# A change to a kernel

A Trainium2 kernel in raw Bass. Each change is traced through the code before it is run; then its result is given, and at the end why.

## The inputs

From the reference program:

~~~python
kernel_name = 'mk_xattn_ffn_d2_seqx_r8_28faa9'
~~~

The reference program's inputs, by name, type and shape:

~~~text
x: float32 [4, 512, 128]
ctx_1024: float32 [4, 77, 128]
mask_BxSxS2_ik0: int32 [4, 512, 77]
L0_xattn_fm_w: float32 [8, 8]
L0_xattn_fm_b: float32 [8]
L0_xattn_fc_w: float32 [128, 256]
L0_xattn_fc_b: float32 [128]
L0_ffn_gate_W: float32 [128, 8]
L0_ffn_W1: float32 [8, 128, 64]
L0_ffn_b1: float32 [8, 64]
L0_ffn_W2: float32 [8, 64, 128]
L0_ffn_b2: float32 [8, 128]
L0_ffn_Ws1: float32 [128, 64]
L0_ffn_bs1: float32 [64]
L0_ffn_Ws2: float32 [64, 128]
L0_ffn_bs2: float32 [128]
L0_ffn_route_scale: float32 []
L1_xattn_Wq: float32 [128, 128]
L1_xattn_bq: float32 [128]
L1_xattn_Wk: float32 [128, 128]
L1_xattn_bk: float32 [128]
L1_xattn_Wv: float32 [128, 128]
L1_xattn_bv: float32 [128]
L1_xattn_Wo: float32 [128, 128]
L1_xattn_bo: float32 [128]
L1_ffn_gate_w: float32 [8, 128]
L1_ffn_gate_up_w: float32 [8, 1024, 128]
L1_ffn_down_w: float32 [8, 128, 512]
~~~

## The kernel

This version passes the check below. Parts that the changes do not touch are left out, as marked.

~~~python
from contextlib import ExitStack
import concourse.bass as bass
from concourse import mybir
F32 = mybir.dt.float32
F32R = mybir.dt.float32r
BF16 = mybir.dt.bfloat16
I32 = mybir.dt.int32
ALU = mybir.AluOpType
ACT = mybir.ActivationFunctionType
AX = mybir.AxisListType
P = 128
NB, SEQ, D = 4, 512, 128
NI = SEQ // P
KEYS = 77
HEADS, HD, FD = 16, 8, 16
GH = 4
NG = HEADS // GH
GK = GH * KEYS
R = P // GH
E0, H0 = 8, 64
E1, F1 = 8, 512
WR = 3
NT = NB * NI
# ... lines 24 to 31 left out
STEPS = NB * NG
# ... lines 33 to 41 left out
    return [(b, n), (b, n + 1)]
TURN_MAX = {NG - 1: 1, 2 * NG - 1: 2, 3 * NG - 2: 3}
# ... lines 44 to 49 stand in the diff
UNROLL = 8
PACK = 6
LOOP0 = 4
LOOP1 = LOOP0 + (NBLK - 1 - LOOP0) // UNROLL * UNROLL
def two_layer_kernel(nc, A, out):
    with ExitStack() as ctx:
        def sem(name):
            return ctx.enter_context(nc.semaphore(name))
        def sb(name, shape, dt=F32, at=ctx):
            return at.enter_context(nc.sbuf_tensor(name, shape, dt))
# ... lines 60 to 66 stand in the diff
        mv = sb("mv", [P, NB, NI, 2])
        rstd = sb("rstd", [P, NB, NI])
# ... lines 69 to 86 stand in the diff
        wT = pack2[:, D:4 * D].rearrange("p (n d) -> p n d", n=3)
        fcT = pack2[:, 4 * D:6 * D].rearrange("p (a d) -> p a d", a=2)
# ... lines 89 to 91 left out
        maskb = mask_i[:, :, :].bitcast(F32)
        keyA = sb("keyA", [P, NB * KEYS])
# ... lines 94 to 107 stand in the diff
        qh = sb("qh", [P, 2, NG, SEQ], F32R, at=l0)
        kst = sb("kst", [P, NG, NB * KEYS + P - KEYS], at=l0)
# ... lines 110 to 114 left out
        pack0 = sb("pack0", [P, P + 2 + GH], at=l0)
# ... lines 116 to 126 left out
        selGt = sb("selGt", [3 * E0, 3, 4 * P], BF16, at=l0)
        rec = sb("rec", [P, 2, NI, GH], at=l0)
        on = sb("on", [P, 2, NI, HEADS * FD], at=l0)
        onT = sb("onT", [P, NI, 2, P], at=l0)
        l0.close()
# ... lines 132 to 139 stand in the diff
        slots = ExitStack()
        b_hot = sb("b_hot", [P, CH * NT, NBLK], BF16, at=slots)
# ... lines 142 to 164 left out
        before = sb("before", [P, E1, E1])
# ... lines 166 to 194 left out
        XT2 = (0, 1, 7, 1)
        XT3 = (5, 5, 5, 1)
        UPT = (2, 3, 0)
        def load_sem(name):
            return sem("ld_" + name)
        ld_x = [load_sem(f"x{b}") for b in range(NB)]
        ld_l0, ld_ctx, ld_w, ld_small, ld_mask = (load_sem(n) for n in ("l0", "ctx", "w", "small", "mask"))
        ld_up = [load_sem(f"up{e}") for e in range(E1)]
        ld_dn = [load_sem(f"dn{e}") for e in range(E1)]
# ... lines 204 to 210 stand in the diff
        pe_fold, dve_fold = sem("pe_fold"), sem("dve_fold")
        dve_mv, dve_xn, pe_xT, xT_ready = sem("dve_mv"), sem("dve_xn"), sem("pe_xT"), sem("act_xT")
        pe_z, act_qs = sem("pe_z"), sem("act_qs")
        pe_max, dve_max, pe_nmT, act_mT = (sem(n) for n in ("pe_max", "dve_max", "pe_nmT", "act_mT"))
        shifted = [[sem(f"shifted{h}{g}") for g in range(NG)] for h in range(2)]
        pe_sc, act_ex, pe_av, act_oT, pe_T, dve_on, pe_onT, act_onT, pe_fc = (
            sem(n) for n in ("pe_sc", "act_ex", "pe_av", "act_oT", "pe_T", "dve_on", "pe_onT", "act_onT", "pe_fc"))
        dve_x = sem("dve_x")
        pe_lg, act_lg, dve_g, pe_gT, dve_gT, pe_G, pe_h, act_h, dve_hg, pe_y = (
            sem(n) for n in ("pe_lg", "act_lg", "dve_g", "pe_gT", "dve_gT", "pe_G", "pe_h", "act_h", "dve_hg", "pe_y"))
        pe_s1, dve_s1, act_s1, pe_pT, act_pT, pe_o1 = (sem(n) for n in ("pe_s1", "dve_s1", "act_s1", "pe_pT", "act_pT", "pe_o1"))
# ... lines 222 to 231 left out
        act_y, dve_y, dve_out = sem("act_y"), sem("dve_y"), sem("dve_out")
# ... lines 233 to 239 left out
        def col(name):
            return A[name].rearrange("(n a) -> n a", a=1)
# ... lines 242 to 248 stand in the diff
            sp.dma_start(x[:, 0, 2:4, :], x_dram[0][:, 2:4, :]).then_inc(ld_x[0], 16)
            sp.dma_start(pack0[:, :], A["pack0"]).then_inc(ld_l0, 16)
            sp.dma_start(ctxT[:, :], A["ctx_1024"]).then_inc(ld_ctx, 16)
            for b in range(1, NB):
# ... lines 253 to 264 stand in the diff
            for g in range(NG):
                sp.wait_ge(act_mT, g + 1)
                sp.dma_start(qs[FD:P:R, 0, g, :], mT0[:, g, :]).then_inc(shifted[0][g], 16)
            for b in range(1, NB):
                sp.wait_ge(act_mT, NG + b)
                for g in range(NG):
                    sp.dma_start(qs[FD:P:R, b, g, :], mT[GH * g:GH * g + GH, b % 2, :]).then_inc(shifted[b % 2][g], 16)
            sp.wait_ge(pe_fc, NB)
            sp.wait_ge(dve_on, STEPS)
            sp.wait_ge(act_onT, NB * NI)
# ... lines 275 to 291 left out
        def wide(ap, *shape):
            return ap.to_broadcast(list(shape))
        @block.gpsimd
        def _(g):
            link = [0]
            def ordered(ins):
                link[0] += 1
                ins.then_inc(pool_const, 1)
                g.wait_ge(pool_const, link[0])
            def band(t, pattern, mult, width, base=0):
                ordered(g.affine_select(out=t, in_=t, compare_op=ALU.is_ge, fill=0.0, base=base,
                                        pattern=pattern, channel_multiplier=mult))
                ordered(g.affine_select(out=t, in_=t, compare_op=ALU.is_ge, fill=0.0, base=width - 1 - base,
                                        pattern=[[-s, n] for s, n in pattern], channel_multiplier=-mult))
            def layernorm_rstd(k, b):
# ... lines 307 to 321 stand in the diff
            ordered(g.memset(neghalf[:, :], -0.5))
            g.memset(Vx[:, :, :], 0.0)
            g.memset(kst[:, :, NB * KEYS:], 0.0).then_inc(pool_zero, 1)
            def spread_keys(b, g0, g1):
                n = g1 - g0
                g.tensor_tensor(kb[:, b, g0:g1, :].bitcast(F32R).rearrange("p g (j k) -> p g j k", j=GH),
                                wide(kst[:, g0:g1, b * KEYS:(b + 1) * KEYS].unsqueeze(2), P, n, GH, KEYS),
                                wide(maskJ[:, :].unsqueeze(1).unsqueeze(3), P, n, GH, KEYS), ALU.mult).then_inc(pool_kb, 1)
# ... lines 330 to 346 left out
            spread_keys(2, 0, NG)
# ... lines 348 to 354 stand in the diff
                round_queries(3, q)
            for part in range(3):
                ordered(g.memset(selGt[:, part, :], 1.0))
# ... lines 358 to 370 stand in the diff
            layernorm_rstd(1, 0)
            layernorm_rstd(1, 1)
            g.wait_ge(dve_fold, 4)
            g.tensor_tensor(maskb[:, :, :].rearrange("p b (i k) -> p b i k", i=NI),
                            maskb[:, :, :].rearrange("p b (i k) -> p b i k", i=NI),
                            wide(keyc[:, :].rearrange("p (b i k) -> p b i k", b=NB, i=1), P, NB, NI, KEYS), ALU.add)\
# ... lines 377 to 386 stand in the diff
                if value is not None:
                    ordered(g.memset(t, value))
# ... lines 389 to 430 left out
        def _(v):
            link = [0]
            def step(ins):
                link[0] += 1
                ins.then_inc(dve_link, 1)
            def settle():
                v.wait_ge(dve_link, link[0])
            def layernorm_stats(b):
                for i in range(NI):
                    step(v.bn_stats(stats[:, b, i, :], x[:, b, i, :]))
                settle()
                for i in range(NI):
                    ins = v.bn_aggr(mv[:, b, i, :], stats[:, b, i, :])
                    if i < NI - 1:
                        step(ins)
                settle()
                ins.then_inc(dve_mv, 1)
            def layernorm_apply(k, b):
                v.wait_ge(pool_rstd, k * NB + b + 1)
                for i in range(NI):
                    v.tensor_scalar(xn[:, b, i, :], x[:, b, i, :], mv[:, b, i, 0:1], rstd[:, b, i:i + 1],
                                    ALU.subtract, ALU.mult).then_inc(dve_xn, 1)
            def first_best(t0, t1, src, best, onehot_):
# ... lines 454 to 466 left out
            def second_best(t0, t1):
                t = slice(t0, t1)
                step(v.scalar_tensor_tensor(out=r_a[:, t, :], in0=r_o1[:, t, :], scalar=-BIG, in1=r_s[:, t, :],
                                            op0=ALU.mult, op1=ALU.add))
                settle()
                first_best(t0, t1, r_a, 2, r_o2)
            def best_weights(t0, t1):
                m, t = r_m, slice(t0, t1)
                step(v.tensor_tensor(m[:, 4, t], m[:, 0, t], m[:, 2, t], ALU.add))
                settle()
                step(v.reciprocal(m[:, 5, t], m[:, 4, t]))
                settle()
                step(v.tensor_tensor(m[:, 0, t], m[:, 0, t], m[:, 5, t], ALU.mult))
                step(v.tensor_tensor(m[:, 2, t], m[:, 2, t], m[:, 5, t], ALU.mult))
                settle()
# ... lines 482 to 488 left out
            def normalise(G):
                b, g = divmod(G, NG)
                v.wait_ge(pe_T, G + 1)
                if b >= 2 and g == 0:
                    v.wait_ge(pe_onT, NI * (b - 1))
                o = bank[7].rearrange("p (i j r) -> p i j r", i=NI, j=GH)
                step(v.reciprocal(rec[:, G % 2, :, :], o[:, :, :, FD]))
                settle()
                v.tensor_tensor(on[:, b % 2, :, GH * FD * g:GH * FD * (g + 1)].rearrange("p i (j f) -> p i j f", j=GH),
                                o[:, :, :, 0:FD], wide(rec[:, G % 2, :, :].unsqueeze(3), P, NI, GH, FD),
                                ALU.mult).then_inc(dve_on, 1)
            def fold(n):
                v.wait_ge(pe_fold, n + 1)
                if n < 2:
                    v.tensor_scalar((KT, VT)[n][:, :], bank[4][:, 0:NB * KEYS], bqkv[:, 1 + n:2 + n], None, ALU.add).then_inc(dve_fold, 1)
# ... lines 504 to 510 stand in the diff
                step(v.tensor_scalar(r_s[:, t, :], r_s[:, t, :], 1.0, None, ALU.add))
                settle()
                step(v.reciprocal(r_s[:, t, :], r_s[:, t, :]))
                settle()
                step(v.tensor_scalar(r_s[:, t, :], r_s[:, t, :], route_scale[:, 0:1], None, ALU.mult))
                settle()
            def gate_parts(t0, t1):
                t, n = slice(t0, t1), t1 - t0
                step(v.tensor_tensor(r_o1[:, t, :], r_o1[:, t, :], wide(r_m[:, 0, t].unsqueeze(2), P, n, E0), ALU.mult))
                step(v.tensor_tensor(r_o2[:, t, :], r_o2[:, t, :], wide(r_m[:, 2, t].unsqueeze(2), P, n, E0), ALU.mult))
# ... lines 521 to 538 stand in the diff
            v.wait_ge(ld_l0, 16)
            v.tensor_tensor(bz[:, :], fmb, sgn, ALU.mult).then_inc(dve_bz, 1)
            v.wait_ge(ld_x[0], 32)
            layernorm_stats(0)
            layernorm_apply(0, 0)
            for b in range(1, 3):
                v.wait_ge(ld_x[b], 16)
                layernorm_stats(b)
            for n in range(NI):
                max_of(0, n)
# ... lines 549 to 555 stand in the diff
                if G >= 2:
                    normalise(G - 2)
# ... lines 558 to 560 left out
                if G == 1:
                    v.wait_ge(ld_x[NB - 1], 16)
                    layernorm_stats(NB - 1)
                if g == 0 and b + 2 < NB:
# ... lines 565 to 620 stand in the diff
                if b >= 2:
# ... lines 622 to 628 left out
                v.scalar_tensor_tensor(out=s, in0=wide(scm[:, b % 2, :].unsqueeze(2), P, NI, KEYS), scalar=-BIG / 2,
                                       in1=s, op0=ALU.max, op1=ALU.subtract).then_inc(dve_s1, 1)
            def low_weights(e):
                for c in range(2):
# ... lines 633 to 635 left out
                    v.tensor_tensor(uplo[:, cols], bank[UPT[c]], uphi[:, cols].bitcast(F32), ALU.subtract).then_inc(dve_upT, 1)
            def attention1_out(b):
                v.wait_ge(pe_o1, b + 1)
# ... lines 639 to 648 stand in the diff
                settle()
                v.wait_ge(dve_x, 2 * NB + b + 1)
# ... lines 651 to 791 left out
        def _(s):
            def copy_xT(k, b, src):
                s.wait_ge(pe_xT, k * NB + b + 1)
                s.activation(xnT[:, b, :], src, ACT.Copy).then_inc(xT_ready, 1)
# ... lines 796 to 808 left out
            def copy_mT0(g):
                s.wait_ge(pe_nmT, g + 1)
                s.activation(mT0[:, g, :], bank[7][0:GH, :], ACT.Copy, scale=-1.0).then_inc(act_mT, 1)
            def copy_mT(b):
                s.wait_ge(pe_nmT, NG + b)
                s.activation(mT[:, b % 2, :], bank[4][0:HEADS, :], ACT.Copy, scale=-1.0).then_inc(act_mT, 1)
            def copy_oT(G):
                s.wait_ge(pe_av, G + 1)
                if G >= 2:
                    s.wait_ge(pe_T, G - 1)
                s.activation(oT[:, G % 2, :], bank[6], ACT.Copy).then_inc(act_oT, 1)
# ... lines 820 to 826 stand in the diff
            keys(NG - 1)
# ... lines 828 to 837 left out
            def gate_exp(part, t0, t1):
                s.wait_ge(pe_lg, part + 1)
# ... lines 840 to 846 stand in the diff
                    queries(b + 2, 0, 2)
# ... lines 848 to 850 left out
                if G < STEPS:
                    for h in range(2):
# ... lines 853 to 858 left out
                        s.activation(ex[0:KEYS, p % RING, :, :], ps[0:KEYS, 2 * h:2 * h + 2, :], ACT.Exp, scale=SCALE).then_inc(act_ex, 1)
# ... lines 860 to 867 left out
                if G in TURN_XN:
# ... lines 869 to 898 stand in the diff
                    s.wait_ge(pe_upT, 3 * e + c + 1)
                    cols = slice((2 * e + c) * SEQ, (2 * e + c + 1) * SEQ)
                    dst = uphi[:, cols] if c < 2 else dnT[:, e * F1:(e + 1) * F1]
                    s.activation(dst, bank[UPT[c]], ACT.Copy).then_inc(act_upT, 1)
# ... lines 903 to 961 left out
        def _(pe):
            def mm(out_, lhsT, rhs, start=True, stop=True):
                return pe.matmul(out_, lhsT, rhs, start=start, stop=stop, skip_group_check=True)
            def transpose_xn(k, b, dst):
                for i in range(NI):
                    pe.wait_ge(dve_xn, (k * NB + b) * NI + i + 1)
                    ins = pe.transpose(dst[:, i * P:(i + 1) * P], xn[:, b, i, :], ident[:, :])
                ins.then_inc(pe_xT, 1)
# ... lines 970 to 1027 left out
            def values(G):
                b, g = divmod(G, NG)
                pe.wait_ge(act_ex, 2 * G + 2)
                if g == 0:
                    pe.wait_ge(act_vx, b + 1)
                if G >= 1:
                    pe.wait_ge(act_oT, G)
                for j in range(GH):
                    ins = mm(bank[6][R * j:R * j + R, :], Vx[:, b, g * P + R * j:g * P + R * j + R],
                             ex[:, (2 * G + j // 2) % RING, j % 2, :])
                ins.then_inc(pe_av, 1)
            def turn_values(G):
                b, g = divmod(G + 2, NG)
                pe.wait_ge(act_oT, G + 1)
                if G >= 1:
                    pe.wait_ge(dve_on, G)
                if G + 1 in TURN_KEYS:
                    pe.wait_ge(act_vx, TURN_KEYS[G + 1] + 1)
                if G + 1 in TURN_XN:
                    pe.wait_ge(xT_ready, TURN_XN[G + 1] + 1)
                if b >= 1 and g == 3:
# ... lines 1049 to 1055 stand in the diff
                ins.then_inc(pe_T, 1)
            def turn_on(b, pair, dst):
                for i in range(2):
                    for a in range(2):
                        at = (2 * i + a) * P
                        ins = pe.transpose(dst[:, at:at + P], on[:, b % 2, 2 * pair + i, a * P:(a + 1) * P], ident[:, :])
# ... lines 1062 to 1071 stand in the diff
                pe.wait_ge(xT_ready, NB + b + 1)
                for i in range(NI):
                    at = (b * NI + i) * E0
                    ins = mm(dst[:, at:at + E0], xnT[:, b, i * P:(i + 1) * P], gate0)
                if last:
                    ins.then_inc(pe_lg, 1)
            def fold(n):
# ... lines 1079 to 1117 left out
                max_job(0, n)
# ... lines 1119 to 1125 stand in the diff
                    queries(b + 2)
                elif G < STEPS:
# ... lines 1128 to 1130 left out
                if G == 0:
                    for n in range(14, HEADS):
# ... lines 1133 to 1141 stand in the diff
                if G in TURN_MAX:
                    turn_max(TURN_MAX[G])
# ... lines 1144 to 1147 left out
                if G in TURN_KEYS:
                    pe.wait_ge(dve_on, G - 1)
                    turn_keys(TURN_KEYS[G], bank[7])
                if G in TURN_XN:
                    if G == 1:
                        pe.wait_ge(act_mT, NG)
                    else:
                        pe.wait_ge(dve_on, G - 1)
                    transpose_xn(0, TURN_XN[G], bank[7])
                if 1 <= b < NB and g >= 2:
                    pe.wait_ge(dve_on, G - 1)
                    turn_on(b - 1, g - 2, bank[7])
                if b >= 2 and g == 0:
                    pe.wait_ge(dve_on, G - 1)
# ... lines 1162 to 1253 stand in the diff
                    pe.wait_ge(dve_s1, b - 1)
                for i in range(NI):
# ... lines 1256 to 1258 left out
            def turn_weights(e):
                pe.wait_ge(ld_up[e], 16)
                pe.wait_ge(ld_dn[e], 16)
                if e == 0:
                    pe.wait_ge(xT_ready, 2 * NB + 1)
# ... lines 1264 to 1301 left out
            def expert_logits(b):
                pe.wait_ge(xT_ready, 3 * NB + b + 1)
                for i in range(NI):
                    at = (b * NI + i) * E1
# ... lines 1306 to 1422 left out
            down(last - 2, last % 2, e[-3])
# ... lines 1424 to 1431 stand in the diff
    pack0 = _np.zeros((NG, GH, HD, P + 2 + GH), _np.float32)
# ... lines 1433 to 1435 left out
    pack0 = pack0.reshape(P, P + 2 + GH)
# ... lines 1437 to 1444 left out
    pack1 = _np.concatenate([
        a["L0_ffn_W1"].transpose(1, 0, 2).reshape(D, E0 * H0), a["L0_ffn_Ws1"], a["L0_ffn_gate_W"],
        a["L0_ffn_W2"].reshape(4, P, D).transpose(1, 0, 2).reshape(P, 4 * D), a["L0_ffn_b1"].reshape(4, P).T], axis=1)
    pack2 = _np.concatenate([
# ... lines 1449 to 1455 stand in the diff
    from concourse import mybir as _mybir
# ... lines 1457 to 1473 left out
~~~

## The check

Each version is built for the chip and then run in the instruction-level simulator with its race detector on. The run must end, and the outputs must be finite and agree with the reference within bounds. A version can fail by a data race, a semaphore race, a deadlock, NaN or inf, wrong values, a read of memory that it has not written, or a refusal by the build. The simulator fills memory that was never written with NaN and refuses most reads of bytes that still belong to an earlier tile.

## Change 1, to the kernel above

~~~diff
--- before.py
+++ after.py
@@ -44,6 +44,9 @@
 TURN_KEYS = {2: 1, NG: 2, 2 * NG + 1: 3}
 TURN_XN = {1: 2, NG + 1: 3}
 EARLY = 2
+GR = 32
+FC_ROW = 3 * E0 + 1
+BR = 3 * GR
 HOT_DVE = 27
 VAL_DVE = 8
 XR = 4
@@ -60,7 +63,6 @@
         ps = ctx.enter_context(nc.psum_tensor("ps", [P, 8, 512], F32))
         bank = [ps[:, i, :] for i in range(8)]
         x = sb("x", [P, NB, NI, D])
-        xb = sb("xb", [P, NB, NI, D])
         xn = sb("xn", [P, NB, NI, D])
         xnT = sb("xnT", [P, NB, SEQ])
         stats = sb("stats", [P, NB, NI, 6])
@@ -69,18 +71,20 @@
         ident = sb("ident", [P, P])
         identb = sb("identb", [P, P], BF16)
         neghalf = sb("neghalf", [P, NI])
-        biases = sb("biases", [P, 3, D])
+        bo = sb("bo", [P, D])
         pack1 = sb("pack1", [P, E0 * H0 + H0 + E0 + 4 * D + 4])
         W1 = pack1[:, 0:E0 * H0]
         Ws1 = pack1[:, E0 * H0:E0 * H0 + H0]
         gate0 = pack1[:, E0 * H0 + H0:E0 * H0 + H0 + E0]
         W2 = pack1[:, E0 * H0 + H0 + E0:E0 * H0 + H0 + E0 + 4 * D].rearrange("p (c d) -> p c d", c=4)
         b1 = pack1[:, E0 * H0 + H0 + E0 + 4 * D:E0 * H0 + H0 + E0 + 4 * D + 4]
-        Ws2 = sb("Ws2", [H0, D])
-        bs1 = sb("bs1", [H0, 1])
-        b2 = sb("b2", [3 * E0, D])
-        b2s = sb("b2s", [3 * E0, 3, D], BF16)
-        b2r = sb("b2r", [3 * E0, D])
+        Ws2 = sb("Ws2", [P, D])
+        bs1 = sb("bs1", [P, 1])
+        b2 = sb("b2", [BR, D])
+        b2p = sb("b2p", [BR, 3, D], BF16)
+        b2s = sb("b2s", [BR, D], BF16)
+        b2r = sb("b2r", [BR, D])
+        onecol = sb("onecol", [BR, 1], BF16)
         route_scale = sb("route_scale", [P, 1])
         pack2 = sb("pack2", [P, 6 * D + E1 + 3])
         wq = pack2[:, 0:D]
@@ -94,14 +98,14 @@
         keyc = sb("keyc", [P, NB * KEYS])
         Vo = sb("Vo", [KEYS, NB, D + 1])
         iota8 = sb("iota8", [P, NT, E0])
-        selG = sb("selG", [3 * E0, 4, P], BF16)
+        selG = sb("selG", [BR, 4, P], BF16)
         r_s = sb("r_s", [P, NT, E0])
         r_a = sb("r_a", [P, NT, E0])
         r_b = sb("r_b", [P, NT, E0])
         r_o1 = sb("r_o1", [P, NT, E0])
         r_o2 = sb("r_o2", [P, NT, E0])
         r_m = sb("r_m", [P, 6, NT])
-        g3 = sb("g3", [P, NT, 3, E0], BF16)
+        g3 = sb("g3", [P, NT, 3, GR], BF16)
         g3r = sb("g3r", [P, NT, E0])
         l0 = ExitStack()
         qs = sb("qs", [P, NB, NG, SEQ], at=l0)
@@ -132,8 +136,8 @@
         mlp = ExitStack()
         hraw = sb("hraw", [P, 2, SEQ], at=mlp)
         hg = sb("hg", [P, 2, 4, SEQ], at=mlp)
-        hs = sb("hs", [H0, 2, SEQ], at=mlp)
-        gT3 = sb("gT3", [3 * E0, NB, SEQ], BF16, at=mlp)
+        hs = sb("hs", [P, 2, SEQ // 2], at=mlp)
+        gT3 = sb("gT3", [BR, NB, SEQ], BF16, at=mlp)
         mlp.close()
         r_hot = sb("r_hot", [P, CH * NT, P], BF16)
         b_val = sb("b_val", [P, CH * NT, 2, NBLK], BF16)
@@ -204,7 +208,7 @@
         stored = sem("stored")
         pool_ident, pool_const, pool_moe, pool_mask, pool_pad, pool_kb = (
             sem("pool_" + n) for n in ("ident", "const", "moe", "mask", "pad", "kb"))
-        pool_xb, pool_rstd = sem("pool_xb"), sem("pool_rstd")
+        pool_rstd, pool_bias = sem("pool_rstd"), sem("pool_bias")
         dve_zero, pool_zero, pool_qh = sem("dve_zero"), sem("pool_zero"), sem("pool_qh")
         dve_link = sem("dve_link")
         dve_bz, pe_kz, act_kst, pe_vt, act_vx = (sem(n) for n in ("dve_bz", "pe_kz", "act_kst", "pe_vt", "act_vx"))
@@ -242,7 +246,7 @@
         def everywhere(name, n=P):
             return A[name].partition_broadcast(n)
         block = ctx.enter_context(nc.Block())
-        N_SMALL = 10
+        N_SMALL = 8
         @block.sync
         def _(sp):
             sp.dma_start(x[:, 0, 0:2, :], x_dram[0][:, 0:2, :]).then_inc(ld_x[0], 16)
@@ -253,12 +257,11 @@
                 sp.dma_start(x[:, b, :, :], x_dram[b]).then_inc(ld_x[b], 16)
             sp.dma_start(pack1[:, :], A["pack1"]).then_inc(ld_small, 16)
             sp.dma_start(pack2[:, :], A["pack2"]).then_inc(ld_w, 16)
-            for n, name in enumerate(("L0_xattn_fc_b", "L0_ffn_bs2", "L1_xattn_bo")):
-                sp.dma_start(biases[:, n, :], everywhere(name)).then_inc(ld_small, 16)
-            sp.dma_start(Ws2[:, :], A["L0_ffn_Ws2"]).then_inc(ld_small, 16)
-            sp.dma_start(bs1[:, :], col("L0_ffn_bs1")).then_inc(ld_small, 16)
-            for t in range(3):
-                sp.dma_start(b2[E0 * t:E0 * t + E0, :], A["L0_ffn_b2"]).then_inc(ld_small, 16)
+            sp.dma_start(bo[:, :], everywhere("L1_xattn_bo")).then_inc(ld_small, 16)
+            for u in range(2):
+                sp.dma_start(Ws2[u * H0:u * H0 + H0, :], A["L0_ffn_Ws2"]).then_inc(ld_small, 16)
+                sp.dma_start(bs1[u * H0:u * H0 + H0, :], col("L0_ffn_bs1")).then_inc(ld_small, 16)
+            sp.dma_start(b2[:, :], A["pack3"]).then_inc(ld_small, 16)
             sp.dma_start(route_scale[:, :], A["L0_ffn_route_scale"].partition_broadcast(P)).then_inc(ld_small, 16)
             for b in range(NB):
                 sp.dma_start(mask_i[:, b, :].rearrange("p (i k) -> p i k", i=NI), mask_dram[b]).then_inc(ld_mask, 16)
@@ -307,15 +310,6 @@
                 g.wait_ge(dve_mv, k * NB + b + 1)
                 ordered(g.tensor_scalar(rstd[:, b, :], mv[:, b, :, 1], EPS, None, ALU.add))
                 g.tensor_tensor(rstd[:, b, :], rstd[:, b, :], neghalf[:, :], ALU.pow).then_inc(pool_rstd, 1)
-            def add_bias(k):
-                for b in range(NB):
-                    if k == 0:
-                        g.wait_ge(ld_x[b], 16)
-                        g.wait_ge(ld_small, 16 * N_SMALL)
-                    else:
-                        g.wait_ge(dve_x, (k - 1) * NB + b + 1)
-                    g.tensor_tensor(xb[:, b, :, :], x[:, b, :, :], wide(biases[:, k:k + 1, :], P, NI, D), ALU.add)\
-                        .then_inc(pool_xb, 1)
             ordered(g.memset(ident[:, :], 1.0))
             band(ident[:, :], [[-1, P]], 1, 1)
             g.tensor_copy(identb[:, :], ident[:, :]).then_inc(pool_ident, 1)
@@ -348,7 +342,6 @@
             for q in range(NG):
                 round_queries(2, q)
             spread_keys(3, 0, NG)
-            add_bias(0)
             ordered(g.iota(iota8[:, :, :], pattern=[[0, NT], [-1, E0]], base=E0, channel_multiplier=0,
                            allow_small_or_imprecise_dtypes=True))
             for q in range(NG):
@@ -358,13 +351,22 @@
                 band(selGt[:, part, :], [[1, 4 * P]], -H0, H0, base=H0 * E0 * part)
             ordered(g.tensor_tensor(selGt[:, 0, :], selGt[:, 0, :], selGt[:, 1, :], ALU.add))
             ordered(g.tensor_tensor(selGt[:, 0, :], selGt[:, 0, :], selGt[:, 2, :], ALU.add))
-            ordered(g.tensor_copy(selG[:, :, :].rearrange("q c r -> q (c r)"), selGt[:, 0, :]))
+            ordered(g.memset(selG[:, :, :], 0.0))
+            ordered(g.tensor_copy(selG[0:3 * E0, :, :].rearrange("q c r -> q (c r)"), selGt[:, 0, :]))
+            ordered(g.memset(g3[:, :, :, :], 0.0))
+            ordered(g.memset(g3[:, :, :, 3 * E0:3 * E0 + 1], 1.0))
             g.wait_ge(ld_small, 16 * N_SMALL)
-            ordered(g.tensor_copy(b2s[:, 0, :], b2[:, :]))
-            ordered(g.tensor_tensor(b2r[:, :], b2[:, :], b2s[:, 0, :], ALU.subtract))
-            ordered(g.tensor_copy(b2s[:, 1, :], b2r[:, :]))
-            ordered(g.tensor_tensor(b2r[:, :], b2r[:, :], b2s[:, 1, :], ALU.subtract))
-            ordered(g.tensor_copy(b2s[:, 2, :], b2r[:, :]))
+            ordered(g.tensor_copy(b2p[:, 0, :], b2[:, :]))
+            ordered(g.tensor_tensor(b2r[:, :], b2[:, :], b2p[:, 0, :], ALU.subtract))
+            ordered(g.tensor_copy(b2p[:, 1, :], b2r[:, :]))
+            ordered(g.tensor_tensor(b2r[:, :], b2r[:, :], b2p[:, 1, :], ALU.subtract))
+            ordered(g.tensor_copy(b2p[:, 2, :], b2r[:, :]))
+            for t in range(3):
+                ordered(g.tensor_copy(b2s[GR * t:GR * t + GR, :], b2p[GR * t:GR * t + GR, t, :]))
+            ordered(g.tensor_tensor(onecol[:, :], identb[0:BR, FC_ROW:FC_ROW + 1],
+                                    identb[0:BR, GR + FC_ROW:GR + FC_ROW + 1], ALU.add))
+            g.tensor_tensor(onecol[:, :], onecol[:, :], identb[0:BR, 2 * GR + FC_ROW:2 * GR + FC_ROW + 1], ALU.add)\
+                .then_inc(pool_bias, 1)
             g.wait_ge(ld_mask, 16 * NB)
             ordered(g.tensor_scalar(maskb[:, :, :], mask_i[:, :, :], 0.0, -BIG, ALU.is_equal, ALU.mult))
             g.memset(Vo[:, :, D:D + 1], 1.0).then_inc(pool_moe, 1)
@@ -377,10 +379,8 @@
                 .then_inc(pool_mask, 1)
             for b in range(2, NB):
                 layernorm_rstd(1, b)
-            add_bias(1)
             for b in range(NB):
                 layernorm_rstd(2, b)
-            add_bias(2)
             for b in range(NB):
                 layernorm_rstd(3, b)
             def const(t, value=None, **iota):
@@ -504,7 +504,9 @@
                 elif n < 4:
                     v.tensor_copy((keyA, keyc)[n - 2][:, :], bank[4][:, 0:NB * KEYS]).then_inc(dve_fold, 1)
                 else:
-                    v.tensor_copy(Vo[:, :, 0:D], bank[4][0:KEYS, :].rearrange("k (b d) -> k b d", b=NB)).then_inc(dve_fold, 1)
+                    v.wait_ge(ld_small, 16 * N_SMALL)
+                    v.tensor_tensor(Vo[:, :, 0:D], bank[4][0:KEYS, :].rearrange("k (b d) -> k b d", b=NB),
+                                    wide(bo[0:KEYS, :].unsqueeze(1), KEYS, NB, D), ALU.add).then_inc(dve_fold, 1)
             def gate_scores(part, t0, t1):
                 t = slice(t0, t1)
                 v.wait_ge(act_lg, part + 1)
@@ -521,18 +523,20 @@
                 settle()
                 step(v.tensor_tensor(g3r[:, t, :], r_o1[:, t, :], r_o2[:, t, :], ALU.add))
                 settle()
-                step(v.tensor_copy(g3[:, t, 0, :], g3r[:, t, :]))
-                settle()
-                step(v.tensor_tensor(g3r[:, t, :], g3r[:, t, :], g3[:, t, 0, :], ALU.subtract))
-                settle()
-                step(v.tensor_copy(g3[:, t, 1, :], g3r[:, t, :]))
-                settle()
-                v.tensor_tensor(g3[:, t, 2, :], g3r[:, t, :], g3[:, t, 1, :], ALU.subtract).then_inc(dve_g, 1)
+                v.wait_ge(pool_moe, 1)
+                step(v.tensor_copy(g3[:, t, 0, 0:E0], g3r[:, t, :]))
+                settle()
+                step(v.tensor_tensor(g3r[:, t, :], g3r[:, t, :], g3[:, t, 0, 0:E0], ALU.subtract))
+                settle()
+                step(v.tensor_copy(g3[:, t, 0, E0:2 * E0], g3r[:, t, :]))
+                settle()
+                step(v.tensor_tensor(g3[:, t, 0, 2 * E0:3 * E0], g3r[:, t, :], g3[:, t, 0, E0:2 * E0], ALU.subtract))
+                settle()
+                v.tensor_copy(g3[:, t, 1:3, 0:3 * E0], wide(g3[:, t, 0:1, 0:3 * E0], P, n, 2, 3 * E0)).then_inc(dve_g, 1)
             def attention_out(b):
                 v.wait_ge(pe_fc, b + 1)
-                v.wait_ge(pool_xb, b + 1)
-                v.tensor_tensor(x[:, b, :, :].rearrange("p i d -> p (i d)"), bank[7 if b < NB - 1 else 0],
-                                xb[:, b, :, :].rearrange("p i d -> p (i d)"), ALU.add).then_inc(dve_x, 1)
+                v.tensor_tensor(x[:, b, :, :].rearrange("p i d -> p (i d)"), bank[0 if b == NB - 2 else 7],
+                                x[:, b, :, :].rearrange("p i d -> p (i d)"), ALU.add).then_inc(dve_x, 1)
                 v.wait_ge(dve_x, b + 1)
                 layernorm_stats(b)
             v.memset(ex[P // 2:P, 0:RING // 2, :, :], 0.0).then_inc(dve_zero, 1)
@@ -549,7 +553,7 @@
             layernorm_apply(0, 1)
             for n in range(NI, HEADS):
                 max_of(0, n)
-            for G in range(STEPS + 2):
+            for G in range(STEPS):
                 b, g = divmod(G, NG)
                 for job in maxima(G, 0):
                     max_of(*job)
@@ -565,56 +569,73 @@
                     layernorm_apply(0, b + 2)
                 if b == NB - 1:
                     fold(g)
-                if G == STEPS:
-                    fold(NG)
-                if b >= 2 and g == 0:
+                if b >= 2 and g == 0 and G < STEPS:
                     attention_out(b - 2)
-                if b >= 2 and g == 1:
+                if b >= 2 and g == 1 and G < STEPS:
                     layernorm_apply(1, b - 2)
-                if G in (STEPS - 2, STEPS):
-                    e = (G - STEPS + 2) // 2
-                    gate_scores(e, e * NI, (e + 1) * NI)
-                    first_best(e * NI, (e + 1) * NI, r_s, 0, r_o1)
-                if G in (STEPS - 1, STEPS + 1):
-                    e = (G - STEPS + 1) // 2
-                    second_best(e * NI, (e + 1) * NI)
-                    best_weights(e * NI, (e + 1) * NI)
-                    gate_parts(e * NI, (e + 1) * NI)
+                if G == STEPS - 3:
+                    gate_scores(0, 0, NI)
+                    first_best(0, NI, r_s, 0, r_o1)
+                if G == STEPS - 2:
+                    second_best(0, NI)
+                    best_weights(0, NI)
+                if G == STEPS - 1:
+                    gate_parts(0, NI)
             def copy_gates(b):
                 v.wait_ge(pe_gT, b + 1)
-                v.tensor_copy(gT3[:, b, :], bank[7].bitcast(BF16)[0:3 * E0, 0:SEQ]).then_inc(dve_gT, 1)
-            for b in range(NB + 1):
-                if b == 1:
-                    layernorm_apply(1, NB - 1)
-                if b < NB:
-                    if b != EARLY:
-                        copy_gates(b)
-                    if b >= 2:
-                        v.wait_ge(pe_y, b - 1)
-                    for c in range(4):
-                        n = 4 * b + c
-                        v.wait_ge(act_h, 5 * b + c + 1)
-                        v.wait_ge(pe_G, n + 1)
-                        v.tensor_tensor(hg[:, b % 2, c, :], hraw[:, n % 2, :], bank[3 + n % 2], ALU.mult).then_inc(dve_hg, 1)
-                        if b == 0 and c == 2:
-                            attention_out(NB - 1)
-                    if b == 1:
-                        tiles = (EARLY * NI, NT)
-                        gate_scores(EARLY, *tiles)
-                        first_best(*tiles, r_s, 0, r_o1)
-                        second_best(*tiles)
-                        best_weights(*tiles)
-                        gate_parts(*tiles)
-                        copy_gates(EARLY)
-                if b >= 1:
-                    v.wait_ge(pe_y, b)
-                    v.wait_ge(pool_xb, NB + b)
-                    v.tensor_tensor(x[:, b - 1, :, :].rearrange("p i d -> p (i d)"), bank[5 + (b - 1) % 2],
-                                    xb[:, b - 1, :, :].rearrange("p i d -> p (i d)"), ALU.add).then_inc(dve_x, 1)
-                    v.wait_ge(dve_x, NB + b)
-                    layernorm_stats(b - 1)
-                if b >= 2:
-                    layernorm_apply(2, b - 2)
+                v.tensor_copy(gT3[:, b, :], bank[7 if b else 5].bitcast(BF16)[0:BR, 0:SEQ]).then_inc(dve_gT, 1)
+            def gated(b, c):
+                n = 4 * b + c
+                if c == 0 and b >= 2:
+                    v.wait_ge(pe_y, b - 1)
+                v.wait_ge(act_h, 5 * b + c + 1)
+                v.wait_ge(pe_G, n + 1)
+                v.tensor_tensor(hg[:, b % 2, c, :], hraw[:, n % 2, :], bank[3 + n % 2], ALU.mult).then_inc(dve_hg, 1)
+            def moe_out(b):
+                v.wait_ge(pe_y, b + 1)
+                v.tensor_tensor(x[:, b, :, :].rearrange("p i d -> p (i d)"), bank[5 + b % 2],
+                                x[:, b, :, :].rearrange("p i d -> p (i d)"), ALU.add).then_inc(dve_x, 1)
+                v.wait_ge(dve_x, NB + b + 1)
+                layernorm_stats(b)
+            normalise(STEPS - 2)
+            copy_gates(0)
+            fold(NG)
+            normalise(STEPS - 1)
+            gated(0, 0)
+            gated(0, 1)
+            attention_out(2)
+            gated(0, 2)
+            gated(0, 3)
+            layernorm_apply(1, 2)
+            gate_scores(1, NI, 2 * NI)
+            first_best(NI, 2 * NI, r_s, 0, r_o1)
+            attention_out(3)
+            second_best(NI, 2 * NI)
+            best_weights(NI, 2 * NI)
+            gate_parts(NI, 2 * NI)
+            layernorm_apply(1, 3)
+            copy_gates(1)
+            for c in range(4):
+                gated(1, c)
+            late = (EARLY * NI, NT)
+            gate_scores(EARLY, *late)
+            first_best(*late, r_s, 0, r_o1)
+            second_best(*late)
+            best_weights(*late)
+            gate_parts(*late)
+            copy_gates(2)
+            moe_out(0)
+            for c in range(4):
+                gated(2, c)
+            moe_out(1)
+            layernorm_apply(2, 0)
+            copy_gates(3)
+            for c in range(4):
+                gated(3, c)
+            moe_out(2)
+            layernorm_apply(2, 1)
+            moe_out(3)
+            layernorm_apply(2, 2)
             def softmax_shift(b):
                 v.wait_ge(pe_s1, b + 1)
                 v.wait_ge(pool_mask, 1)
@@ -639,10 +660,9 @@
                 o = ps[:, 6:8, 0:2 * (D + 1)].rearrange("p a (i d) -> p a i d", i=2)
                 step(v.reciprocal(srec[:, b % 2, :].rearrange("p (a i) -> p a i", a=2), o[:, :, :, D]))
                 settle()
-                v.wait_ge(pool_xb, 2 * NB + b + 1)
                 for t in range(NI):
                     ins = v.scalar_tensor_tensor(out=x[:, b, t, :], in0=o[:, t // 2, t % 2, 0:D], scalar=srec[:, b % 2, t:t + 1],
-                                                 in1=xb[:, b, t, :], op0=ALU.mult, op1=ALU.add)
+                                                 in1=x[:, b, t, :], op0=ALU.mult, op1=ALU.add)
                     if t < NI - 1:
                         step(ins)
                 ins.then_inc(dve_x, 1)
@@ -820,7 +840,7 @@
             def copy_onT(b, pair):
                 s.wait_ge(pe_onT, b * NI + 2 * pair + 2)
                 s.activation(onT[:, 2 * pair:2 * pair + 2, :, :].rearrange("p i a t -> p (i a t)"),
-                             bank[7 if b < NB - 1 else 0], ACT.Copy).then_inc(act_onT, 2)
+                             bank[7], ACT.Copy).then_inc(act_onT, 2)
             for g in range(NG - 1):
                 keys(g)
             copy_xT(0, 0, bank[0])
@@ -840,7 +860,7 @@
                 s.activation(r_s[:, t0:t1, :],
                              bank[5 if part < EARLY else 0][:, t0 * E0:t1 * E0].rearrange("p (i e) -> p i e", i=t1 - t0),
                              ACT.Exp, scale=-1.0).then_inc(act_lg, 1)
-            for G in range(STEPS + 1):
+            for G in range(STEPS):
                 b, g = divmod(G, NG)
                 turned = g == NG - 1 and b + 2 < NB
                 if turned:
@@ -869,30 +889,37 @@
                     copy_xT(0, TURN_XN[G], bank[7])
                 if 1 <= b < NB and g >= 2:
                     copy_onT(b - 1, g - 2)
-                if b == NB - 1:
-                    if g % 2 == 0:
-                        copy_xT(1, g // 2, bank[5])
-                    else:
-                        gate_exp(g // 2, (g // 2) * NI, (g // 2 + 1) * NI)
+                if G == STEPS - 5:
+                    copy_xT(1, 0, bank[5])
+                if G == STEPS - 4:
+                    gate_exp(0, 0, NI)
+                if G == STEPS - 2:
+                    copy_xT(1, 1, bank[5])
+                if G == STEPS - 1:
+                    gate_exp(1, NI, 2 * NI)
             s.wait_ge(ld_small, 16 * N_SMALL)
+            def gelu0(b, c):
+                n = 5 * b + c
+                s.wait_ge(pe_h, n + 1)
+                if c < 4:
+                    m = 4 * b + c
+                    if m >= 2:
+                        s.wait_ge(dve_hg, m - 1)
+                    s.activation(hraw[:, m % 2, :], bank[1 + n % 2], ACT.Gelu, bias=b1[:, c:c + 1]).then_inc(act_h, 1)
+                else:
+                    if b >= 2:
+                        s.wait_ge(pe_y, b - 1)
+                    s.activation(hs[:, b % 2, :], bank[1 + n % 2][:, 0:SEQ // 2], ACT.Gelu, bias=bs1[:, 0:1]).then_inc(act_h, 1)
             for b in range(NB):
                 for c in range(5):
-                    n = 5 * b + c
-                    s.wait_ge(pe_h, n + 1)
-                    if c < 4:
-                        m = 4 * b + c
-                        if m >= 2:
-                            s.wait_ge(dve_hg, m - 1)
-                        s.activation(hraw[:, m % 2, :], bank[1 + n % 2], ACT.Gelu, bias=b1[:, c:c + 1]).then_inc(act_h, 1)
-                    else:
-                        if b >= 2:
-                            s.wait_ge(pe_y, b - 1)
-                        s.activation(hs[:, b % 2, :], bank[1 + n % 2][0:H0, :], ACT.Gelu, bias=bs1[:, 0:1]).then_inc(act_h, 1)
-                    if b == 0 and c in (1, 2):
-                        copy_onT(NB - 1, c - 1)
+                    gelu0(b, c)
+                    if b == 0 and c == 0:
+                        copy_oT(STEPS - 1)
+                    if b == 0 and c in (2, 3):
+                        copy_onT(NB - 1, c - 2)
                     if b == 1 and c in (0, 1):
                         copy_xT(1, EARLY + c, bank[0])
-                    if b == 1 and c == 2:
+                    if b == 1 and c == 4:
                         gate_exp(EARLY, EARLY * NI, NT)
             def copy_weights(e):
                 for c in range(3):
@@ -1049,7 +1076,7 @@
                     pe.wait_ge(act_onT, NI * (b - 1) + 2)
                 if b >= 2 and g == 0:
                     pe.wait_ge(act_onT, NI * (b - 1))
-                if b >= 2 and g == 1:
+                if 2 <= b < NB and g == 1:
                     pe.wait_ge(dve_x, b - 1)
                 for i in range(NI):
                     ins = pe.transpose(bank[7][:, i * P:(i + 1) * P], oT[:, G % 2, i * P:(i + 1) * P], ident[:, :])
@@ -1062,10 +1089,12 @@
                 ins.then_inc(pe_onT, 2)
             def project(b, dst):
                 pe.wait_ge(ld_w, 16)
+                pe.wait_ge(pool_bias, 1)
                 pe.wait_ge(act_onT, (b + 1) * NI)
                 for i in range(NI):
                     for a in range(2):
-                        ins = mm(dst[:, i * D:(i + 1) * D], onT[:, i, a, :], fcT[:, a, :], a == 0, a == 1)
+                        mm(dst[:, i * D:(i + 1) * D], onT[:, i, a, :], fcT[:, a, :], a == 0, False)
+                    ins = mm(dst[:, i * D:(i + 1) * D], wide(onecol[:, 0:1], BR, P), b2s[:, :], False, True)
                 ins.then_inc(pe_fc, 1)
             def gate_logits(b, last, dst):
                 pe.wait_ge(ld_small, 16 * N_SMALL)
@@ -1119,7 +1148,7 @@
             turn_max0(1)
             for n in range(10, 14):
                 max_job(0, n)
-            for G in range(STEPS + 2):
+            for G in range(STEPS):
                 b, g = divmod(G, NG)
                 turned = g == NG - 1 and b + 2 < NB
                 if turned:
@@ -1133,9 +1162,11 @@
                         max_job(0, n)
                 for job in maxima(G, 0):
                     max_job(*job)
+                if G in (STEPS - 4, STEPS - 1):
+                    gate_logits(0 if G < STEPS - 1 else 1, True, bank[5])
                 if G >= 2:
                     turn_values(G - 2)
-                if 1 <= G <= STEPS:
+                if G >= 1:
                     values(G - 1)
                 for job in maxima(G, 1):
                     max_job(*job)
@@ -1162,92 +1193,114 @@
                     project(b - 2, bank[7])
                 if b == NB - 1:
                     fold(g)
-                    if g == 0:
-                        transpose_xn(1, 0, bank[5])
-                    elif g == 2:
-                        pe.wait_ge(act_lg, 1)
-                        transpose_xn(1, 1, bank[5])
-                    else:
-                        gate_logits(g // 2, True, bank[5])
-                if G == STEPS:
-                    fold(NG)
+                if G == STEPS - 5:
+                    pe.wait_ge(dve_max, HEADS * NB)
+                    transpose_xn(1, 0, bank[5])
+                if G == STEPS - 2:
+                    pe.wait_ge(act_lg, 1)
+                    transpose_xn(1, 1, bank[5])
             def turn_gates(b):
                 pe.wait_ge(dve_g, min(b, EARLY) + 1)
                 if b == 0:
-                    pe.wait_ge(dve_on, STEPS)
+                    pe.wait_ge(act_lg, EARLY)
+                elif b == 1:
+                    pe.wait_ge(dve_x, NB)
                 else:
                     pe.wait_ge(dve_gT, b)
+                dst = bank[7 if b else 5].bitcast(BF16)
                 for i in range(NI):
-                    ins = pe.transpose(bank[7].bitcast(BF16)[0:3 * E0, i * P:(i + 1) * P],
-                                       g3[:, b * NI + i].rearrange("p a e -> p (a e)"), identb[:, :])
+                    ins = pe.transpose(dst[0:BR, i * P:(i + 1) * P],
+                                       g3[:, b * NI + i].rearrange("p t c -> p (t c)"), identb[:, :])
                 ins.then_inc(pe_gT, 1)
             def hidden(b, c):
                 n = 5 * b + c
                 if n >= 2:
                     pe.wait_ge(act_h, n - 1)
                 if c < 4:
-                    mm(bank[1 + n % 2], W1[:, c * P:(c + 1) * P], xnT[:, b, :]).then_inc(pe_h, 1)
+                    ins = mm(bank[1 + n % 2], W1[:, c * P:(c + 1) * P], xnT[:, b, :])
                 else:
-                    mm(bank[1 + n % 2][0:H0, :], Ws1, xnT[:, b, :]).then_inc(pe_h, 1)
+                    for u in range(2):
+                        ins = mm(bank[1 + n % 2][u * H0:u * H0 + H0, 0:SEQ // 2], Ws1,
+                                 xnT[:, b, u * (SEQ // 2):(u + 1) * (SEQ // 2)])
+                ins.then_inc(pe_h, 1)
             def spread_gates(b, c):
                 m = 4 * b + c
                 if c == 0:
                     pe.wait_ge(dve_gT, b + 1)
+                if m == 1:
+                    pe.wait_ge(dve_fold, NG + 1)
                 if m >= 2:
                     pe.wait_ge(dve_hg, m - 1)
                 mm(bank[3 + m % 2], selG[:, c, :], gT3[:, b, :]).then_inc(pe_G, 1)
+            def moe_out(p):
+                pe.wait_ge(dve_hg, 4 * p + 4)
+                pe.wait_ge(act_h, 5 * p + 5)
+                if p >= 2:
+                    pe.wait_ge(dve_x, NB + p - 1)
+                for i in range(NI):
+                    o = bank[5 + p % 2][:, i * D:(i + 1) * D]
+                    tok = slice(i * P, (i + 1) * P)
+                    half = slice(i // 2 * H0, i // 2 * H0 + H0)
+                    for c in range(4):
+                        mm(o, hg[:, p % 2, c, tok], W2[:, c, :], c == 0, False)
+                    mm(o, hs[half, p % 2, i % 2 * P:(i % 2 + 1) * P], Ws2[half, :], False, False)
+                    ins = mm(o, gT3[:, p, tok], b2s[:, :], False, True)
+                ins.then_inc(pe_y, 1)
             pe.wait_ge(pool_moe, 1)
             pe.wait_ge(ld_small, 16 * N_SMALL)
             pe.wait_ge(act_ex, 2 * STEPS)
-            pe.wait_ge(act_lg, EARLY)
-            pe.wait_ge(act_oT, STEPS)
-            pe.wait_ge(dve_fold, NG + 1)
-            for b in range(NB + 1):
-                if b < NB:
-                    for c in range(5):
-                        hidden(b, c)
-                        if c == 1:
-                            turn_gates(b)
-                        if c == 2:
-                            spread_gates(b, 0)
-                        if c >= 2:
-                            spread_gates(b, c - 1)
-                        if b == 0 and c in (1, 2):
-                            if c == 1:
-                                pe.wait_ge(dve_on, STEPS)
-                            else:
-                                pe.wait_ge(act_onT, (NB - 1) * NI + 2)
-                            turn_on(NB - 1, c - 1, bank[0])
-                        if b == 0 and c == 3:
-                            project(NB - 1, bank[0])
-                        if b == 1 and c == 0:
-                            pe.wait_ge(dve_x, NB)
-                            transpose_xn(1, EARLY, bank[0])
-                        if b == 1 and c == 1:
-                            pe.wait_ge(xT_ready, NB + EARLY + 1)
-                            transpose_xn(1, NB - 1, bank[0])
-                        if b == 1 and c == 2:
-                            pe.wait_ge(xT_ready, 2 * NB)
-                            for e in range(EARLY, NB):
-                                gate_logits(e, e == NB - 1, bank[0])
-                if b == NB:
-                    pe.wait_ge(act_lg, EARLY + 1)
-                    transpose_xn(2, 0, bank[XT2[0]])
-                if b >= 1:
-                    p = b - 1
-                    pe.wait_ge(dve_hg, 4 * b)
-                    pe.wait_ge(act_h, 5 * b)
-                    if p >= 2:
-                        pe.wait_ge(dve_x, NB + p - 1)
-                    for i in range(NI):
-                        o = bank[5 + p % 2][:, i * D:(i + 1) * D]
-                        tok = slice(i * P, (i + 1) * P)
-                        for c in range(4):
-                            mm(o, hg[:, p % 2, c, tok], W2[:, c, :], c == 0, False)
-                        mm(o, hs[:, p % 2, tok], Ws2[:, :], False, False)
-                        for t in range(3):
-                            ins = mm(o, gT3[:, p, tok], b2s[:, t, :], False, t == 2)
-                    ins.then_inc(pe_y, 1)
+            hidden(0, 0)
+            values(STEPS - 1)
+            turn_values(STEPS - 2)
+            hidden(0, 1)
+            turn_gates(0)
+            fold(NG)
+            turn_values(STEPS - 1)
+            hidden(0, 2)
+            spread_gates(0, 0)
+            pe.wait_ge(act_onT, (NB - 1) * NI)
+            project(NB - 2, bank[0])
+            spread_gates(0, 1)
+            hidden(0, 3)
+            pe.wait_ge(dve_on, STEPS)
+            turn_on(NB - 1, 0, bank[7])
+            spread_gates(0, 2)
+            hidden(0, 4)
+            pe.wait_ge(act_onT, (NB - 1) * NI + 2)
+            turn_on(NB - 1, 1, bank[7])
+            spread_gates(0, 3)
+            project(NB - 1, bank[7])
+            hidden(1, 0)
+            pe.wait_ge(dve_x, NB - 1)
+            transpose_xn(1, EARLY, bank[0])
+            hidden(1, 1)
+            turn_gates(1)
+            hidden(1, 2)
+            pe.wait_ge(xT_ready, NB + EARLY + 1)
+            transpose_xn(1, NB - 1, bank[0])
+            spread_gates(1, 0)
+            spread_gates(1, 1)
+            hidden(1, 3)
+            spread_gates(1, 2)
+            hidden(1, 4)
+            spread_gates(1, 3)
+            pe.wait_ge(xT_ready, 2 * NB)
+            for e in range(EARLY, NB):
+                gate_logits(e, e == NB - 1, bank[0])
+            moe_out(0)
+            for b in range(2, NB):
+                for c in range(5):
+                    hidden(b, c)
+                    if c == 1:
+                        turn_gates(b)
+                    if c == 2:
+                        spread_gates(b, 0)
+                    if c >= 2:
+                        spread_gates(b, c - 1)
+                moe_out(b - 1)
+            pe.wait_ge(act_lg, EARLY + 1)
+            transpose_xn(2, 0, bank[XT2[0]])
+            moe_out(NB - 1)
             def scores1(b):
                 pe.wait_ge(xT_ready, 2 * NB + b + 1)
                 if b >= 2:
@@ -1424,8 +1477,7 @@
             turn_h(last, last % 2)
             down(last - 1, 1 - last % 2, e[-2])
             down(last, last % 2, e[-1])
-_INS = ["x", "ctx_1024", "mask_BxSxS2_ik0", "L0_xattn_fc_b", "L0_ffn_b2", "L0_ffn_Ws2", "L0_ffn_bs1", "L0_ffn_bs2",
-        "L0_ffn_route_scale", "L1_xattn_bo", "L1_ffn_gate_up_w", "L1_ffn_down_w"]
+_INS = ["x", "ctx_1024", "mask_BxSxS2_ik0", "L0_ffn_Ws2", "L0_ffn_bs1", "L0_ffn_route_scale", "L1_xattn_bo", "L1_ffn_gate_up_w", "L1_ffn_down_w"]
 def _packed(a):
     import numpy as _np
     fm_w, fm_b = a["L0_xattn_fm_w"], a["L0_xattn_fm_b"]
@@ -1449,7 +1501,12 @@
         a["L1_xattn_Wq"], a["L1_xattn_Wk"].T, a["L1_xattn_Wv"].T, a["L1_xattn_Wo"].T,
         a["L0_xattn_fc_w"].T.reshape(2, P, D).transpose(1, 0, 2).reshape(P, 2 * D), a["L1_ffn_gate_w"].T,
         a["L1_xattn_bq"][:, None], a["L1_xattn_bk"][:, None], a["L1_xattn_bv"][:, None]], axis=1)
-    return {"pack0": pack0, "pack1": pack1, "pack2": pack2}
+    pack3 = _np.zeros((3, GR, D), _np.float32)
+    for t in range(3):
+        pack3[:, t * E0:t * E0 + E0] = a["L0_ffn_b2"]
+    pack3[:, FC_ROW - 1] = a["L0_ffn_bs2"]
+    pack3[:, FC_ROW] = a["L0_xattn_fc_b"]
+    return {"pack0": pack0, "pack1": pack1, "pack2": pack2, "pack3": pack3.reshape(3 * GR, D)}
 def kernel(**inputs):
     import numpy as _np
     import concourse.bacc as _bacc
~~~

### Trace

1. Hunks, in order.
   - Constants: GR=32, FC_ROW=25, BR=96.
   - SBUF: xb and biases go; bo, b2p and onecol arrive. Ws2, bs1, b2, b2s, selG, g3, hs and gT3 are reshaped.
   - Semaphores: pool_xb goes, pool_bias comes. N_SMALL 10→8.
   - SP: new loads, with two halves of Ws2 and bs1, and pack3.
   - Pool: add_bias is removed; selG, g3, b2s and onecol are built.
   - DVE: fold(4) adds bo; g3 gets a new layout; x is updated in place; the tail is unrolled by hand.
   - ACT: copy_xT, gate_exp, copy_oT and copy_onT move; hs has two halves.
   - PE: project adds a bias matmul. project(2) goes to bank 0, project(3) to bank 7, turn_gates(0) to bank 5. The tail is unrolled.
   - Host: pack3.

2. ld_small increments: pack1, bo, Ws2 twice, bs1 twice, b2 and route_scale make 8 DMAs. N_SMALL=8 agrees, so every wait is for 128.

3. Is the bias algebra right? pack3 is [3,32,D], reshaped to 96 rows: rows 0–23 of each group hold b2 three times, row 24 bs2, row 25 fc_b. b2s takes piece t for group t from b2p. g3 columns 0–23 hold hi, mid and lo, copied into groups 1 and 2, and column 24 is 1.0. Hence gT3ᵀ·b2s gives (hi+mid+lo)·(sum of pieces)+bs2. Column 25 is zero, so fc_b stays out. onecol sums identb columns 25, 57 and 89, giving ones at rows 25, 57 and 89: only fc_b. selG is zero beyond row 23, so spread_gates sees group 0 alone. For bo, Vo gains it on each key, and division by the sum from the ones column returns it once.

4. First writers. selG and g3 are memset whole in `ordered` form. b2s has 3×32 rows written. onecol reads identb, whose copy increments only pool_ident; several later `ordered` Pool instructions have been waited on, and both sides use the same partitions, hence the same Q7 cores, each working through its share in turn. DVE writes g3 after `v.wait_ge(pool_moe, 1)`. iota8 is now used at G=13, but layernorm_apply(1,0) at G=9 waits on pool_rstd 5, which Pool raises after pool_moe.

5. New operands. onecol broadcast is [96,128] with step 0, inside the weight-load step range. K=96 starts at partition 0. hidden(b,4) writes partitions 0–63 and 64–127, columns 0–255: distinct column tiles. In moe_out `hs[half]` and `Ws2[half]` both start at 0 or 64; tokens i=2,3 map to half 1, columns 0 and 128, matching the halves of xnT. Could row tiles collide in bank 5 or 6? Between two half-height matmuls there is always a K=96 and a K=128 matmul spanning their rows, so the row tiles of the Trainium skill's PSUM warning are not adjacent. The g3 copy has three free dims and disjoint source and destination. DVE ops have one PSUM input each.

6. Space and overlay. xb alone frees 8192 bytes; g3 grows by 2304, so the total falls. mlp starts where qs (32768 bytes) starts: hraw 0–4K, hg 4–20K, hs 20–22K, gT3 22–26K, all over qs. hidden(0,0) now precedes values(15), but that reads ex and Vx beyond qs. `pe.wait_ge(act_ex, 2 * STEPS)` puts every score matmul before the first hidden.

7. x in place. attention_out(b) waits dve_x b+1 after writing; moe_out waits NB+b+1. Each later read of x by DVE is therefore behind a wait, and ld_x was waited on before the stats.

8. Loop end. PE G=11 transposes xn(1,0) to bank 5 after dve_max 64. TURN_MAX reaches batch 3 at G=10, so those jobs should be issued; max_of's increment is left out. ACT G=11 gives xT_ready 5; PE G=12 logits; ACT G=12 act_lg 1; DVE G=13 gate_scores. PE G=14 waits act_lg 1, then transposes; ACT gives xT_ready 6; PE G=15 logits, and act_lg reaches 2. No item waits on a later one.

9. project(0) at G=8 now waits pool_bias. Pool must pass round_queries(3), whose queries are issued on PE and ACT at G=7. Its body is left out; nothing printed makes it depend on project(0). ld_small has no dependence either.

10. Tail, first part. values(15) needs act_oT 15, from ACT G=15. turn_values(14) needs dve_on 14 and act_onT 12. turn_gates(0) waits dve_g 1 and act_lg 2, so bank 5 is free. DVE: normalise(14), copy_gates(0), fold(4). turn_values(15) needs act_oT 16: ACT does it after gelu0(0,0), which needs only pe_h 1. spread_gates(0,1) uses bank 4 after dve_fold 5.

11. project(2) reads onT; copy_onT(3,0) overwrites it after pe_onT 14, raised by a later matmul, and matmuls complete in program order. turn_on(3,0) waits dve_on 16, so bank 7 is free. ACT gelu0(0,2) needs dve_hg 1, then copies; gelu0(0,3) needs dve_hg 2, then gives act_onT 16. DVE does gated(0,0) and (0,1) before attention_out(2), whose pe_fc 3 came earlier on PE. project(3) uses bank 7.

12. Batch 1. transpose_xn(1,2) to bank 0 waits dve_x 3. turn_gates(1) waits dve_x 4 and dve_g 2; DVE supplies both before copy_gates(1). transpose_xn(1,3) waits xT_ready 7, and its dve_xn comes before copy_gates(1). spread_gates(1,2) waits dve_hg 5: gated(1,0) needs act_h 6 and pe_G 5, both present. gate_exp(2) follows act_h 10; PE hidden(1,4) needs act_h 8 only.

13. moe_out(0) takes bank 5 after dve_gT 1; moe_out(1) takes bank 6 after act_oT 16. Batch 2: turn_gates(2) needs dve_g 3; spread_gates(2,2) needs dve_hg 9, after DVE's moe_out(0) with pe_y 1. Batch 3: DVE moe_out(1) needs pe_y 2, raised before hidden(3,0). PE moe_out(2) needs dve_x 5, moe_out(3) dve_x 6. transpose_xn(2,0) needs layernorm_apply(2,0), placed before copy_gates(3). hs slot reuse at b=2,3 waits pe_y 1,2.

14. Weighing: no printed line leaves a fault. The riskiest new access is project(2) and attention_out(2) in bank 0 beside the next transpose there, closed by `pe.wait_ge(dve_x, NB - 1)`. The residue lies in the unseen max_of and round_queries. The forecast is a pass.

Verdict before the run: it passes the check (chance of passing: 82 in 100).

### Result

The version failed with a data race.

~~~text
PsumBankConflict: PSUM bank conflict (core 0): PE WRITE(ps) and the earlier PE WRITE(ps) both use PSUM bank 5, partitions 0-31, and nothing orders them: the earlier instruction is PE instruction #513 and engine PE is only synchronized with PE instructions through #489. PSUM collision: two Tensor Engine matmuls from different row tiles (stationary operands at SBUF partitions 0 and 64, tiling mode 64x128) write the same PSUM bank quadrant (partitions 0-127 and 0-127) without ordering. The PE array runs different row tiles of one tiling mode concurrently; on trn2 this is NRT error 1004 (PSUM_COLLISION) at 4 or more fp32 columns per matmul and silently wrong sums at 1-2 columns.
Prior Instruction I-3197 :  PE Matmult out=[dt.float32@ps_set+2688:[[4096, 128], [1, 128]]] in=[dt.float32@Ws2_set:[[128, 64], [1, 128]], dt.float32@hs_set+128:[[512, 64], [1, 128]]] start_tensor_calc=False stop_tensor_calc=False tile_size=(64, 128) tile_position=(0, 0) 
Current Instruction I-3203 :  PE Matmult out=[dt.float32@ps_set+2816:[[4096, 128], [1, 128]]] in=[dt.float32@Ws2_set+8192:[[128, 64], [1, 128]], dt.float32@hs_set+32768:[[512, 64], [1, 128]]] start_tensor_calc=False stop_tensor_calc=False tile_size=(64, 128) tile_position=(64, 0) 
Prior Instruction Traceback:
  File
~~~

## Trying a fix

The message names two PE matmuls into bank 5. Prior I-3197 writes `ps` offset 2688, which is 5*512+128, so it is `i = 1` of PE's `moe_out(0)`; its operands start at partition 0. Current I-3203 writes 2816, `i = 2`, with operands at partition 64. The earlier one is #513, and PE is synchronized only through #489. The traceback is cut. The change's line `mm(o, hs[half, ...], Ws2[half, :], False, False)` made these two row tiles. Step 5 dismissed the collision because K=96 and K=128 matmuls stand between, but queue order is no completion wait. A repair must complete half 0 before half 1 writes. A semaphore between them keeps the split `hs`, and being inside `moe_out` it also mends bank 6. `hidden(b, 4)` uses column tiles on one row tile.

~~~diff
--- before.py
+++ after.py
@@ -209,5 +209,5 @@
         pool_ident, pool_const, pool_moe, pool_mask, pool_pad, pool_kb = (
             sem("pool_" + n) for n in ("ident", "const", "moe", "mask", "pad", "kb"))
-        pool_rstd, pool_bias = sem("pool_rstd"), sem("pool_bias")
+        pool_rstd, pool_bias, pe_rows = sem("pool_rstd"), sem("pool_bias"), sem("pe_rows")
         dve_zero, pool_zero, pool_qh = sem("dve_zero"), sem("pool_zero"), sem("pool_qh")
         dve_link = sem("dve_link")
@@ -1244,6 +1244,10 @@
                     for c in range(4):
                         mm(o, hg[:, p % 2, c, tok], W2[:, c, :], c == 0, False)
+                    if i == 2:
+                        pe.wait_ge(pe_rows, p + 1)
                     mm(o, hs[half, p % 2, i % 2 * P:(i % 2 + 1) * P], Ws2[half, :], False, False)
                     ins = mm(o, gT3[:, p, tok], b2s[:, :], False, True)
+                    if i == 1:
+                        ins.then_inc(pe_rows, 1)
                 ins.then_inc(pe_y, 1)
             pe.wait_ge(pool_moe, 1)
~~~

The last matmul of `i = 1` raises `pe_rows` to p+1, after both half-0 matmuls, and PE waits for it before the first half-1 matmul. Its increment precedes the wait in the same queue, so no deadlock arises. Reuse of bank 5 or 6 at p+2 is already behind `dve_x`. One more semaphore is needed; the total is partly unseen. The main risk is a later fault that this stop hid, in the rest of the tail or the left-out second layer. Chance of passing: 85 in 100.

The patched version passed the check.

The pass shows that the wait on `pe_rows` closes the reported conflict and that the check finds no further fault; the patched version was not run on a chip. Completing half 0 before half 1 writes is not the only possible repair, as the try says with "must": the rule also allows the two halves to write different banks. The patch cures the fault and keeps the split `hs`. It gives up any overlap of the last half-0 matmul with the first half-1 matmul. The increment could also sit on the `hs` matmul of `i == 1` itself, since matmuls complete in program order; that form was not run.

## Why change 1 failed

In PE `moe_out(p)`, all four token tiles go to `bank[5 + p % 2]`, while `half` moves the operands' start partition at i=2. The rule comes from the Trainium skill's page "PSUM — Partial Sum Buffer": different row tiles may not access one PSUM bank at the same time, and software has to keep them apart. The check asks for that order even across the one K=96 and four K=128 matmuls in between.

Before the change, `hs` and `Ws2` had H0=64 rows from partition 0, so these matmuls had a single row tile.

A real overlap would harm a chip (error 1004, at 128 columns). Whether these two can overlap across the full-height matmuls was not run. So the harm here is unclear.

The trace in hindsight. Step 5 went wrong. It asked the right question, "Could row tiles collide in bank 5 or 6?", and closed it with "there is always a K=96 and a K=128 matmul spanning their rows". It took non-adjacent row tiles for ordered ones, while the warning it cited asks software for synchronization.

The printed code showed the conflict: `half` changes at i=2, `bank[5 + p % 2]` does not, and no wait stood inside the `for i in range(NI)` loop.

Step 14's "no printed line leaves a fault" falls with it. It named `project(2)` and `attention_out(2)` in bank 0 as the riskiest new access, while the one that failed was the one that step 5 had set aside.

To carry over. When a change makes short-K matmuls start at different partitions (0, 32, 64 or 96), check that two row tiles of one tiling mode never write the same PSUM bank and quadrant without an explicit drain between them or a wait, direct or through another engine, that shows the earlier one complete. The check does not count full-height matmuls in between as that ordering.
